# A change to a kernel

A Trainium2 kernel in Tile for eight cores. Each change is traced through the code before it is run; then its result is given, and at the end why.

## The inputs

From the reference program:

~~~python
kernel_name = 'mk_sandwich_d2_jaxref_r8_bed21e'
~~~

The reference program's inputs, by name, type and shape, before any split over the cores:

~~~text
L0_attn_x: bfloat16 [32, 256, 128]
L0_ffn_weight: bfloat16 [128, 128]
L0_ffn_aux_weight1: bfloat16 [128, 128]
L0_ffn_aux_weight2: bfloat16 [128, 128]
L0_ffn_bias: bfloat16 [128]
L1_attn_Wq1: bfloat16 [128, 128]
L1_attn_Wk1: bfloat16 [128, 128]
L1_attn_Wq2: bfloat16 [128, 128]
L1_attn_Wk2: bfloat16 [128, 128]
L1_attn_Wv: bfloat16 [128, 128]
L1_attn_Wout: bfloat16 [128, 128]
L1_ffn_gate_w: bfloat16 [128, 32]
L1_ffn_shared_gate_w: bfloat16 [128, 256]
L1_ffn_shared_up_w: bfloat16 [128, 256]
L1_ffn_shared_down_w: bfloat16 [256, 128]
L1_ffn_routed_gate_w: bfloat16 [32, 128, 256]
L1_ffn_routed_up_w: bfloat16 [32, 128, 256]
L1_ffn_routed_down_w: bfloat16 [32, 256, 128]
~~~

## The kernel

This version passes the check below. Parts that the changes do not touch are left out, as marked.

~~~python
import numpy as np
import concourse.bass as bass
from concourse import mybir
BF = mybir.dt.bfloat16
FH = mybir.dt.float16
F32 = mybir.dt.float32
I32 = mybir.dt.int32
U32 = mybir.dt.uint32
A = mybir.AluOpType
AF = mybir.ActivationFunctionType
AX = mybir.AxisListType
C = 64
NOV = 15
# ... lines 14 to 19 stand in the diff
    c = {}
    inv = 1.0 / 10000.0 ** (np.arange(0, 8, 2, dtype=np.float32) / 8.0)
    fr = np.arange(256, dtype=np.float32)[:, None] * inv[None, :]
    def bf(a):
        import ml_dtypes
        return a.astype(np.float32).astype(ml_dtypes.bfloat16).astype(np.float32)
    cos, sin = bf(np.cos(fr)), bf(np.sin(fr))
    rope = np.zeros((128, 2, 16), np.float32)
    for hf in range(2):
        cc, ss = cos[hf * 128:hf * 128 + 128], sin[hf * 128:hf * 128 + 128]
# ... lines 30 to 42 stand in the diff
    for l in range(256):
        perm[l % 128, l // 128, l % 2, l // 2] = 1
    parts = [("ident", np.eye(128)), ("rope", rope.reshape(128, 32)), ("cmask", p[:, None] <= p[None, :]),
# ... lines 46 to 52 stand in the diff
        off[n] = (o, o + v.shape[1])
        o += v.shape[1]
    return np.ascontiguousarray(np.concatenate([v.astype(np.float32) for _, v in parts], 1).astype(np.float16)), off
def kernel(tc, ins, outs, stop=None):
    nc = tc.nc
    cst, coff = consts()
    v_, g_, s_, t_ = nc.vector, nc.gpsimd, nc.scalar, nc.tensor
    import contextlib
    es = contextlib.ExitStack()
    with es:
        K = es.enter_context(tc.sbuf_pool(name="K", bufs=1))
        x0 = K.tile([128, 8, 128], BF, name="x0")
        xin = ins["L0_attn_x"].rearrange("b (f p) d -> p (b f) d", p=128)
        for q in range(4):
# ... lines 67 to 77 stand in the diff
                  "L1_attn_Wq2", "L1_attn_Wk2", "L1_attn_Wv", "L1_attn_Wout"]):
            wl[n] = K.tile([128, 128], BF, name="w_" + n)
            (nc.sync if i % 2 else nc.scalar).dma_start(wl[n][:], ins[n][:, :])
        bias = K.tile([1, 128], BF, name="bias")
        nc.scalar.dma_start(bias[:], ins["L0_ffn_bias"].rearrange("(o d) -> o d", o=1))
        nc.sync.dma_start(ct[:, c1:c2], cd[:, c1:c2])
        identb = K.tile([128, 128], BF, name="identb")
        g_.tensor_copy(identb[:], identh)
# ... lines 86 to 91 stand in the diff
        sgu = K.tile([128, 2, 256], BF, name="sgu")
        sdw = K.tile([128, 2, 128], BF, name="sdw")
        W = K.tile([128, 32, 768], BF, name="W")
        Wov = K.tile([128, NOV, 768], BF, name="Wov")
        def late_loads(after):
            v_.tensor_copy(W[0:1, :, 0:768:256], after.unsqueeze(2).to_broadcast([1, 32, 3]))
            v_.tensor_copy(ct[0:1, c2:c2 + 1], after[0:1, 0:1])
            nc.sync.dma_start(ct[:, c2:], cd[:, c2:])
            g_.tensor_copy(sid[:], CT["sid"])
            nc.sync.dma_start(gw[:], ins["L1_ffn_gate_w"][:, :])
# ... lines 102 to 104 left out
            for i in range(4):
                e = slice(8 * i, 8 * i + 8)
                nc.sync.dma_start(W[:, e, 0:256], ins["L1_ffn_routed_gate_w"][e].rearrange("e h i -> h e i"))
                nc.sync.dma_start(W[:, e, 256:512], ins["L1_ffn_routed_up_w"][e].rearrange("e h i -> h e i"))
                nc.sync.dma_start(W[:, e, 512:768], ins["L1_ffn_routed_down_w"][e].rearrange("e (p a) h -> p e (a h)", a=2))
        cnt = [0]
        def rstd_of(var, n, scale=1.0):
            cnt[0] += 1
            u = f"rs{cnt[0]}"
            vv = K.tile([128, n], F32, name=u + "v")
            y = K.tile([128, n], F32, name=u + "y")
            q = K.tile([128, n], F32, name=u + "q")
# ... lines 117 to 123 stand in the diff
            return y
        def bn(src, n):
            cnt[0] += 1
            u = f"st{cnt[0]}"
            st = K.tile([128, n, 6], F32, name=u + "s")
            mv = K.tile([128, n, 2], F32, name=u + "m")
            for i in range(n):
                v_.bn_stats(st[:, i, :], src(i))
                v_.bn_aggr(mv[:, i, :], st[:, i, :])
            return mv
        def negmr(mv, r, n):
            cnt[0] += 1
            b = K.tile([128, n], F32, name=f"nm{cnt[0]}")
            v_.scalar_tensor_tensor(b[:], mv[:, :, 0], -1.0, r[:], A.mult, A.mult)
            return b
        def sumsq(src, n):
            cnt[0] += 1
            ss = K.tile([128, n], F32, name=f"ss{cnt[0]}")
            junk = K.tile([128, 128], BF, name=f"jk{cnt[0]}", tag="junk")
            for i in range(n):
                s_.activation(junk[:], src(i), AF.Square, accum_out=ss[:, i:i + 1])
            return ss
        def transp(dst, src, ps, ident, gs=(0, 1), tag="tp"):
            for g in gs:
                pt = ps.tile([128, 512], FH, name="tpf", tag=tag)
                for i in range(4):
                    t_.transpose(pt[:, i * 128:i * 128 + 128], src(g * 4 + i), ident)
                s_.activation(dst[:, g * 512:g * 512 + 512], pt[:], AF.Copy)
        with tc.psum_pool(name="pp", bufs=2) as ps:
            def wT(n, dst):
                pt = ps.tile([128, 128], BF, name="wtp", tag="wtp")
# ... lines 155 to 161 left out
            M = K.tile([128, 128], BF, name="M")
            pt = ps.tile([128, 128], F32, name="wpm", tag="wpm")
            t_.matmul(pt[:], lhsT=W1T[:], rhs=wl["L0_ffn_aux_weight2"][:], start=True, stop=True)
            s_.activation(B1[:], pt[:], AF.Copy)
            pt = ps.tile([128, 128], F32, name="wpm", tag="wpm")
            t_.matmul(pt[:], lhsT=W0T[:], rhs=B1[:], start=True, stop=True)
            s_.activation(M[:], pt[:], AF.Copy)
            Wp = K.tile([128, 640], BF, name="Wp")
            for i, n in enumerate(["Wq1", "Wk1", "Wq2", "Wk2", "Wv"]):
                wT("L1_attn_" + n, Wp[:, i * 128:i * 128 + 128])
            v_.tensor_scalar(Wp[:, 512:640], Wp[:, 512:640], 1.0 / 64.0, None, op0=A.mult)
            WoT = K.tile([128, 128], BF, name="WoT")
            wT("L1_attn_Wout", WoT[:])
            wom = K.tile([128, 1], F32, name="wom")
            v_.tensor_reduce(wom[:], WoT[:], AX.X, A.add)
            v_.tensor_scalar(wom[:], wom[:], 1.0 / 128.0, None, op0=A.mult)
            v_.tensor_scalar(WoT[:], WoT[:], wom[:, 0:1], None, op0=A.subtract)
            WoR = K.tile([128, 8, 128], BF, name="WoR")
            for pr in range(8):
# ... lines 181 to 191 stand in the diff
            r = rstd_of(mv[:, :, 1], 4)
            for i in range(4):
                v_.tensor_scalar(y[:, g * 4 + i, :], x0[:, g * 4 + i, :], mv[:, i, 0:1], r[:, i:i + 1], op0=A.subtract, op1=A.mult)
            mu.append(mv)
        mine = K.tile([128, 16], F32, name="mine")
        for hf in range(2):
            v_.tensor_reduce(mine[:, hf * 8:hf * 8 + 8], y[:].rearrange("p (b f) (h d) -> p f d b h", f=2, d=8)[:, hf], AX.XY, A.add)
        every = K.tile([128, 8, 16], F32, name="every")
        with tc.collective(replica_groups=[list(range(8))], shared_outs=[every[:]], sems=1) as cc:
            (rv,) = cc.sems
# ... lines 202 to 208 stand in the diff
        v_.tensor_scalar(msh[:], msum[:], 1.0 / 512.0, None, op0=A.mult)
        with tc.psum_pool(name="p0", bufs=1) as ps:
            mT = K.tile([8, 256], FH, name="mT")
            pm = ps.tile([8, 256], FH, name="pm")
            for hf in range(2):
                t_.transpose(pm[:, hf * 128:hf * 128 + 128], msh[:, hf * 8:hf * 8 + 8], identh)
            v_.tensor_copy(mT[:], pm[:])
# ... lines 216 to 234 stand in the diff
                v_.tensor_scalar(ex[:, ih, :], ex[:, ih, :], rinv[:, ih:ih + 1], None, op0=A.mult)
            pT = ps.tile([128, 2, 256], FH, name="pT")
# ... lines 237 to 413 stand in the diff
            ov = KM.tile([128, 32], F32, name="ov")
            v_.tensor_scalar(ov[:], ni[:], 0.0, None, op0=A.max)
            oend = KM.tile([128, 32], F32, name="oend")
            v_.tensor_tensor_scan(oend[:], ov[:], ov[:], 0.0, A.add, A.bypass)
# ... lines 418 to 439 stand in the diff
            v_.tensor_scalar(gt[:], rank[:], float(C), None, op0=A.is_ge)
            v_.tensor_tensor(bo[:], bo[:], ba[:], A.subtract)
# ... lines 442 to 493 stand in the diff
                PT = WM.tile([128, 1024], BF, name="PT", tag="PT")
                v_.tensor_scalar(PT[:], srow[:], sid[:, b2:b2 + 1], None, op0=A.is_equal)
                ws = [W[:, b, :] if b < 32 else Wov[:, b - 32, :] for b in range(b2 * 2, b2 * 2 + nb)]
                for bl in range(nb):
                    b = b2 * 2 + bl
                    for j in range(4):
                        off = (j // 2) * 256 + j % 2
                        t_.matmul(pg[:, bl, j, :], lhsT=ws[bl][:, off:off + 255:2], rhs=xgT[:, b * C:b * C + C], start=True, stop=True)
                sg = WM.tile([128, 2, 2, C], BF, name="sgr", tag="sgr")
# ... lines 503 to 508 stand in the diff
                        t_.matmul(pd[64 * bl:64 * bl + 64, :], lhsT=hr[:, bl, a, :], rhs=ws[bl][:, 512 + a * 128:512 + a * 128 + 128],
# ... lines 510 to 523 stand in the diff
            nb = negmr(mv, rr, 4)
            for i in range(4):
                s_.activation(mn[:, r, i, :], mo[r][:, i, :], AF.Identity, scale=rr[:, i:i + 1], bias=nb[:, i:i + 1])
            v_.tensor_tensor(res[:, :, r, :], mn[:, r], x3p[:, r], A.add)
        with tc.collective(replica_groups=[list(range(8))], shared_outs=[allr[:]], sems=1) as cc:
            (rv,) = cc.sems
            cc.remote_dma_broadcast_einops(allr[:], res[:].rearrange("p b r d -> p (b r d)"), remote_sem=rv, repeat="R p f -> S p R f")
            cc.wait_inc(rv, 16, acquire=[allr[:]])
# ... lines 532 to 534 left out
~~~

## The check

Each version is built for the chip and then run in the instruction-level simulator with its race detector on. The run must end, and the outputs must be finite and agree with the reference within bounds. A version can fail by a data race, a semaphore race, a deadlock, NaN or inf, wrong values, a read of memory that it has not written, or a refusal by the build. The simulator fills memory that was never written with NaN and refuses most reads of bytes that still belong to an earlier tile. Tile gives a tile its slot at its first write; tiles of one tag take their slots in the order in which the code first writes them, while other ready work may be reordered; a deadlock over slots is found when the kernel is built. The race detector takes semaphore waits and drains, with what follows from them, as order. Queue order serves between TensorE's matmuls and transposes, except in the row-tile case below; on another engine it does not order a compute instruction's write after an earlier compute instruction's read, whatever the distance. It also counts as data races, when nothing orders them, two engines on one PSUM bank and 32-partition quadrant, reads included; two matmuls from different row tiles of one tiling mode into one bank and quadrant; and two Pool instructions in which different Q7 cores both read or both write the same 16 partitions, the cores being counted from each operand's start partition. A wait on an engine's compute instruction covers its earlier compute instructions. Most reads of SBUF or PSUM bytes last written under another tensor's name are refused, padding included.

## Change 1, to the kernel above

~~~diff
--- before.py
+++ after.py
@@ -14,6 +14,7 @@
 NBLK = 32 + NOV
 S = NBLK * C
 SO = 1536
+LAG = 11.0
 def input_shard_spec():
     return {"L0_attn_x": (("core_a", "core_b", "hbm"), None, None)}
 def consts():
@@ -30,13 +31,11 @@
         rope[:, hf, 0:8] = np.concatenate([cc, cc], 1)
         rope[:, hf, 8:16] = np.concatenate([ss, -ss], 1)
     p = np.arange(128)
-    R = np.zeros((128, 8, 2, 8, 8), np.float32)
     R2 = np.zeros((128, 8, 2, 8, 8), np.float32)
     for pr in range(8):
         for hl in range(2):
             for j in range(8):
                 for d in range(8):
-                    R[(2 * pr + hl) * 8 + j, pr, hl, j, d] = 1
                     R2[(2 * pr + hl) * 8 + d, pr, hl, j, d] = 1
     e = np.arange(32)
     perm = np.zeros((128, 2, 2, 128), np.float32)
@@ -46,7 +45,7 @@
              ("tri", p[:, None] < p[None, :]), ("hm", (p[:, None] // 8) % 4 == np.arange(4)[None, :]),
              ("small", np.concatenate([np.tile((32 - e)[None], (128, 1)), np.tile((e * C)[None], (128, 1)),
                                        np.tile(np.arange(16)[None], (128, 1))], 1)),
-             ("perm", perm.reshape(128, 512)), ("R", R.reshape(128, 1024)), ("R2", R2.reshape(128, 1024)),
+             ("perm", perm.reshape(128, 512)), ("R2", R2.reshape(128, 1024)),
              ("sid", p[:, None] + 128 * np.arange(24)[None, :] - SO), ("iota", np.tile((np.arange(S) - SO)[None], (128, 1)))]
     off, o = {}, 0
     for n, v in parts:
@@ -67,11 +66,11 @@
             (nc.scalar if q % 2 else nc.sync).dma_start(x0[:, 2 * q:2 * q + 2, :], xin[:, 2 * q:2 * q + 2, :])
         ct = K.tile([128, cst.shape[1]], FH, name="ct")
         cd = nc.inline_tensor(cst, name="cst")
-        c1 = coff["R"][0]
+        c1 = coff["R2"][0]
         c2 = coff["sid"][0]
         nc.sync.dma_start(ct[:, 0:c1], cd[:, 0:c1])
         CT = {n: ct[:, lo:hi] for n, (lo, hi) in coff.items()}
-        identh, rope, cmask, tri, hmh, small, Rm, R2 = (CT[n] for n in ["ident", "rope", "cmask", "tri", "hm", "small", "R", "R2"])
+        identh, rope, cmask, tri, hmh, small, R2 = (CT[n] for n in ["ident", "rope", "cmask", "tri", "hm", "small", "R2"])
         perm = CT["perm"].rearrange("p (f r t) -> p f r t", f=2, r=2)
         wl = {}
         for i, n in enumerate(["L0_ffn_weight", "L0_ffn_aux_weight1", "L0_ffn_aux_weight2", "L1_attn_Wq1", "L1_attn_Wk1",
@@ -86,6 +85,9 @@
         hm = K.tile([128, 4], F32, name="hmf")
         g_.tensor_copy(hm[:], hmh)
         sid = K.tile([128, 24], F32, name="sidf")
+        cm4 = K.tile([128, 4, 128], BF, name="cm4")
+        for a in range(4):
+            g_.tensor_copy(cm4[:, a, :], cmask)
         ones = K.tile([128, 128], BF, name="ones")
         g_.memset(ones[:], 1.0)
         gw = K.tile([128, 32], BF, name="gw")
@@ -117,7 +119,7 @@
             v_.tensor_scalar(vv[:], var, float(scale), 1e-5, op0=A.mult, op1=A.add)
             v_.tensor_scalar(y[:].bitcast(I32), vv[:].bitcast(I32), 1, None, op0=A.logical_shift_right)
             v_.tensor_scalar(y[:].bitcast(I32), y[:].bitcast(I32), -1.0, float(0x5F3759DF), op0=A.mult, op1=A.add)
-            for _ in range(3):
+            for _ in range(2):
                 v_.scalar_tensor_tensor(q[:], y[:], -0.5, y[:], A.mult, A.mult)
                 v_.tensor_tensor(q[:], q[:], vv[:], A.mult)
                 v_.scalar_tensor_tensor(y[:], q[:], 1.5, y[:], A.add, A.mult)
@@ -181,11 +183,8 @@
                 pt = ps.tile([128, 128], F32, name="wpm", tag="wpm")
                 t_.matmul(pt[:], lhsT=R2[:, pr * 128:pr * 128 + 128], rhs=WoT[:], start=True, stop=True)
                 s_.activation(WoR[:, pr, :], pt[:], AF.Copy)
-        el = contextlib.ExitStack()
-        KL = el.enter_context(tc.sbuf_pool(name="KL", bufs=1))
-        y = KL.tile([128, 8, 128], FH, name="y")
-        xc = KL.tile([128, 8, 128], F32, name="xc")
-        x1 = K.tile([128, 8, 128], F32, name="x1")
+        y = K.tile([128, 8, 128], FH, name="y")
+        xb = [K.tile([128, 2, 128], F32, name=f"xb{b}") for b in range(4)]
         mu = []
         for g in range(2):
             mv = bn(lambda i: x0[:, g * 4 + i, :], 4)
@@ -202,7 +201,9 @@
             cc.remote_dma_broadcast_einops(every[:], mine[:], remote_sem=rv, repeat="R p f -> S p R f")
             cc.wait_inc(rv, 16, acquire=[every[:]])
         for i in range(8):
-            g_.tensor_scalar(xc[:, i, :], x0[:, i, :], mu[i // 4][:, i % 4, 0:1], None, op0=A.subtract)
+            g_.tensor_scalar(xb[i // 2][:, i % 2, :], x0[:, i, :], mu[i // 4][:, i % 4, 0:1], None, op0=A.subtract)
+        dum = K.tile([1, 8], F32, name="dum")
+        g_.memset(dum[:], 0.0)
         msum = K.tile([128, 16], F32, name="msum")
         v_.tensor_reduce(msum[:], every[:].rearrange("p r c -> p c r"), AX.X, A.add)
         msh = K.tile([128, 16], FH, name="msh")
@@ -216,19 +217,20 @@
             pang = ps.tile([128, 2, 256], F32, name="pang")
             for ih in range(2):
                 t_.matmul(pang[:, ih, :], lhsT=mT[:, ih * 128:ih * 128 + 128], rhs=mT[:], start=True, stop=True)
-            ang = KL.tile([128, 2, 256], F32, name="ang")
+            ang = K.tile([128, 2, 256], F32, name="ang")
             v_.tensor_scalar(ang[:], pang[:], float(np.pi), float(-np.pi), op0=A.min, op1=A.max)
             s_.activation(ang[:], ang[:], AF.Sin, scale=0.5)
+            s_.activation(dum[0:1, 0:2], dum[0:1, 0:2], AF.Exp)
             late_loads(msum[0:1, 0:1].to_broadcast([1, 32]))
-            lg = KL.tile([128, 2, 256], F32, name="lg")
+            lg = K.tile([128, 2, 256], F32, name="lg")
             v_.tensor_tensor(lg[:], ang[:], ang[:], A.mult)
             mx = K.tile([128, 2], F32, name="mx")
-            v_.tensor_reduce(mx[:], lg[:], AX.X, A.max)
-            v_.tensor_scalar(mx[:], mx[:], -1.0, None, op0=A.mult)
-            ex = KL.tile([128, 2, 256], FH, name="ex")
+            v_.tensor_reduce(mx[:], lg[:], AX.X, A.max, negate=True)
+            ex = K.tile([128, 2, 256], FH, name="ex")
             rsum = K.tile([128, 2], F32, name="rsum")
             for ih in range(2):
                 s_.activation(ex[:, ih, :], lg[:, ih, :], AF.Exp, bias=mx[:, ih:ih + 1], accum_out=rsum[:, ih:ih + 1])
+            s_.activation(dum[0:1, 2:4], dum[0:1, 2:4], AF.Silu)
             rinv = K.tile([128, 2], F32, name="rinv")
             v_.reciprocal(rinv[:], rsum[:])
             for ih in range(2):
@@ -237,177 +239,232 @@
             for ih in range(2):
                 for jh in range(2):
                     t_.transpose(pT[:, jh, ih * 128:ih * 128 + 128], ex[:, ih, jh * 128:jh * 128 + 128], identh)
-            eT = KL.tile([128, 2, 256], FH, name="eT")
+            eT = K.tile([128, 2, 256], FH, name="eT")
             s_.activation(eT[:], pT[:], AF.Copy)
-            yv = y[:].rearrange("p (b f) d -> p b f d", f=2)
-            for g in range(2):
-                po = [ps.tile([128, 2, 128], F32, name=f"po{g}{ih}") for ih in range(2)]
-                for ih in range(2):
-                    for jh in range(2):
-                        t_.matmul(po[ih][:], lhsT=eT[:, jh, ih * 128:ih * 128 + 128], rhs=yv[:, 2 * g:2 * g + 2, jh, :], start=jh == 0, stop=jh == 1)
-                src = lambda i: po[i % 2][:, i // 2, :]
-                mv = bn(src, 4)
-                r = rstd_of(mv[:, :, 1], 4)
-                for i in range(4):
-                    v_.scalar_tensor_tensor(x1[:, g * 4 + i, :], src(i), r[:, i:i + 1], xc[:, g * 4 + i, :], A.mult, A.add)
-        x2 = K.tile([128, 8, 128], F32, name="x2")
-        n1 = KL.tile([128, 8, 128], FH, name="n1")
-        n1T = KL.tile([128, 1024], FH, name="n1T")
-        th = KL.tile([128, 8, 128], F32, name="th")
-        with tc.psum_pool(name="p1", bufs=2) as ps:
-            for g in range(2):
-                tl = lambda i: slice(g * 4 + i, g * 4 + i + 1)
-                ss = sumsq(lambda i: x1[:, g * 4 + i, :], 4)
-                r = rstd_of(ss[:], 4, 1.0 / 128.0)
-                for i in range(4):
-                    s_.activation(n1[:, g * 4 + i, :], x1[:, g * 4 + i, :], AF.Copy, scale=r[:, i:i + 1])
-                transp(n1T, lambda i: n1[:, i, :], ps, identh, gs=(g,))
-                ph = ps.tile([128, 512], F32, name="ph", tag="ph")
-                for i in range(4):
-                    o = ph[:, i * 128:i * 128 + 128]
-                    t_.matmul(o, lhsT=n1T[:, (g * 4 + i) * 128:(g * 4 + i) * 128 + 128], rhs=M[:], start=True, stop=False)
-                    t_.matmul(o, lhsT=ones[0:1, :], rhs=bias[:], start=False, stop=True)
-                s_.activation(th[:, g * 4:g * 4 + 4, :], ph[:].rearrange("p (a d) -> p a d", a=4), AF.Tanh)
-                mv = bn(lambda i: th[:, g * 4 + i, :], 4)
-                r = rstd_of(mv[:, :, 1], 4)
-                nb = negmr(mv, r, 4)
-                for i in range(4):
-                    s_.activation(th[:, g * 4 + i, :], th[:, g * 4 + i, :], AF.Identity, scale=r[:, i:i + 1], bias=nb[:, i:i + 1])
-                v_.tensor_tensor(x2[:, g * 4:g * 4 + 4, :], th[:, g * 4:g * 4 + 4, :], x1[:, g * 4:g * 4 + 4, :], A.add)
-        el.close()
-        x3 = K.tile([128, 8, 128], F32, name="x3")
-        n2 = K.tile([128, 8, 128], FH, name="n2")
-        zT = K.tile([128, 1024], FH, name="zT")
-        for g in range(2):
-            ss = sumsq(lambda i: x2[:, g * 4 + i, :], 4)
-            r = rstd_of(ss[:], 4, 1.0 / 128.0)
-            for i in range(4):
-                s_.activation(n2[:, g * 4 + i, :], x2[:, g * 4 + i, :], AF.Copy, scale=r[:, i:i + 1])
-        with tc.sbuf_pool(name="ka", bufs=1) as KA, tc.sbuf_pool(name="wa", bufs=2) as WP:
-            q2T = KA.tile([128, 1024], FH, name="q2T")
-            k1T = KA.tile([128, 1024], FH, name="k1T")
-            q1T = KA.tile([128, 1024], FH, name="q1T")
-            vv = KA.tile([128, 8, 128], FH, name="vv")
-            qr = KA.tile([128, 8, 512], FH, name="qr")
-            with tc.psum_pool(name="p2", bufs=2) as ps:
-                transp(zT, lambda i: n2[:, i, :], ps, identh)
-                for i in range(8):
-                    pq = ps.tile([128, 512], F32, name="pq", tag="pq")
-                    pv = ps.tile([128, 128], F32, name="pv", tag="pv")
-                    t_.matmul(pq[:], lhsT=zT[:, i * 128:i * 128 + 128], rhs=Wp[:, 0:512], start=True, stop=True)
-                    t_.matmul(pv[:], lhsT=zT[:, i * 128:i * 128 + 128], rhs=Wp[:, 512:640], start=True, stop=True)
-                    q0 = WP.tile([128, 64, 8], FH, name="q0", tag="q0")
-                    s_.activation(q0[:].rearrange("p a d -> p (a d)"), pq[:], AF.Copy)
-                    s_.activation(vv[:, i, :], pv[:], AF.Copy)
-                    r = rope[:, (i % 2) * 16:(i % 2) * 16 + 16]
-                    q3 = WP.tile([128, 64, 8], FH, name="q3", tag="q3")
-                    qo = qr[:, i, :].rearrange("p (a d) -> p a d", d=8)
-                    v_.tensor_tensor(qo, q0[:], r[:, 0:8].unsqueeze(1).to_broadcast([128, 64, 8]), A.mult)
-                    v_.tensor_tensor(q3[:, :, 0:4], q0[:, :, 4:8], r[:, 8:12].unsqueeze(1).to_broadcast([128, 64, 4]), A.mult)
-                    v_.tensor_tensor(q3[:, :, 4:8], q0[:, :, 0:4], r[:, 12:16].unsqueeze(1).to_broadcast([128, 64, 4]), A.mult)
-                    v_.tensor_tensor(qo, qo, q3[:], A.add)
-                transp(q1T, lambda i: qr[:, i, 0:128], ps, identh)
-                transp(k1T, lambda i: qr[:, i, 128:256], ps, identh)
-                transp(q2T, lambda i: qr[:, i, 256:384], ps, identh)
-            q1bd = KA.tile([128, 4, 1024], FH, name="q1bd")
-            for hh in range(4):
-                v_.tensor_scalar(q1bd[:, hh, :], q1T[:], hm[:, hh:hh + 1], None, op0=A.mult)
-            q2r = KA.tile([128, 8, 1024], BF, name="q2r")
-            with tc.psum_pool(name="p3", bufs=2) as ps:
-                for pr in range(8):
-                    for g in range(2):
-                        pr_ = ps.tile([128, 512], F32, name="prep", tag="prep")
-                        t_.matmul(pr_[:], lhsT=Rm[:, pr * 128:pr * 128 + 128], rhs=q2T[:, g * 512:g * 512 + 512], start=True, stop=True)
-                        s_.activation(q2r[:, pr, g * 512:g * 512 + 512], pr_[:], AF.Copy)
-            Sf = [KA.tile([128, 16, 64], BF, name=f"Sf{i}") for i in range(2)]
-            for x in Sf:
-                g_.memset(x[:], 0.0)
-            with tc.psum_pool(name="p4", bufs=1) as ps:
-                for i in range(8):
-                    hf = i % 2
-                    tk = slice(i * 128, i * 128 + 128)
-                    KV = WP.tile([128, 16, 8, 8], BF, name="KV", tag="KV")
-                    k2 = qr[:, i, 384:512].rearrange("p (h j) -> p h j", j=8)
-                    vi = vv[:, i, :].rearrange("p (h d) -> p h d", d=8)
-                    g_.tensor_tensor(KV[:], k2.unsqueeze(3).to_broadcast([128, 16, 8, 8]),
-                                     vi.unsqueeze(2).to_broadcast([128, 16, 8, 8]), A.mult)
-                    KVf = KV[:].rearrange("p h j d -> p (h j d)")
-                    s1m = WP.tile([128, 16, 128], BF, name="s1m", tag="s1m")
-                    for a in range(4):
-                        pst = ps.tile([128, 512], F32, name=f"ps{a}", tag=f"ps{a}")
-                        t_.matmul(pst[:], lhsT=k1T[32 * a:32 * a + 32, tk], rhs=q1bd[32 * a:32 * a + 32, :, tk], start=True, stop=True, tile_position=(32 * a, 0))
-                        v_.tensor_tensor(s1m[:, 4 * a:4 * a + 4, :], pst[:].rearrange("p (h q) -> p h q", h=4),
-                                         cmask[:].unsqueeze(1).to_broadcast([128, 4, 128]), A.mult)
-                    if hf == 0:
-                        psS = ps.tile([128, 256], F32, name="psS", tag="psS")
-                        for a in range(4):
-                            t_.matmul(psS[32 * a:32 * a + 32, :], lhsT=qr[:, i, 128 + 32 * a:128 + 32 * a + 32], rhs=KVf[:, 256 * a:256 * a + 256],
-                                      start=True, stop=True, tile_position=(0, 32 * a))
-                        Sfb = Sf[(i // 2) % 2]
-                        for a in range(4):
-                            rs_ = slice(32 * a, 32 * a + 32)
-                            v_.tensor_tensor(Sfb[rs_, 4 * a:4 * a + 4, :], psS[rs_, :].rearrange("p (h e) -> p h e", h=4),
-                                             hm[rs_, :].unsqueeze(2).to_broadcast([32, 4, 64]), A.mult)
-                    ZQ = WP.tile([128, 8, 128], BF, name="ZQ", tag="ZQ")
-                    for g in range(2):
-                        pz = ps.tile([128, 4, 128], F32, name=f"pz{g}", tag=f"pz{g}")
-                        for pl in range(4):
-                            pr = g * 4 + pl
-                            if hf == 1:
-                                t_.matmul(pz[:, pl, :], lhsT=Sfb[:, 2 * pr:2 * pr + 2, :].rearrange("p h e -> p (h e)"),
-                                          rhs=q1T[:, tk], start=True, stop=False, skip_group_check=True)
-                            for hl in range(2):
-                                h = pr * 2 + hl
-                                t_.matmul(pz[64 * hl:64 * hl + 64, pl, :], lhsT=KVf[:, h * 64:h * 64 + 64], rhs=s1m[:, h, :],
-                                          start=hf == 0, stop=True, tile_position=(0, 64 * hl), skip_group_check=True)
-                        v_.tensor_tensor(ZQ[:, g * 4:g * 4 + 4, :], pz[:], q2r[:, g * 4:g * 4 + 4, tk], A.mult)
-                    po = ps.tile([128, 128], F32, name="pw", tag="pw")
-                    for pr in range(8):
-                        t_.matmul(po[:], lhsT=ZQ[:, pr, :], rhs=WoR[:, pr, :], start=pr == 0, stop=pr == 7)
-                    mv = bn(lambda _: po[:], 1)
-                    r = rstd_of(mv[:, :, 1], 1)
-                    v_.scalar_tensor_tensor(x3[:, i, :], po[:], r[:, 0:1], x2[:, i, :], A.mult, A.add)
+        yv = y[:].rearrange("p (b f) d -> p b f d", f=2)
         KM = es.enter_context(tc.sbuf_pool(name="KM", bufs=1))
-        tn = KM.tile([128, 8, 128], FH, name="tn")
-        tT = KM.tile([128, 1024], FH, name="tT")
-        for g in range(2):
-            ss = sumsq(lambda i: x3[:, g * 4 + i, :], 4)
-            r = rstd_of(ss[:], 4, 1.0 / 128.0)
-            for i in range(4):
-                s_.activation(tn[:, g * 4 + i, :], x3[:, g * 4 + i, :], AF.Copy, scale=r[:, i:i + 1])
-        xf = KM.tile([128, 8, 128], FH, name="xf")
-        for i in range(8):
-            g_.tensor_scalar(xf[:, i, :], x3[:, i, :], mu[i // 4][:, i % 4, 0:1], None, op0=A.add)
         lmax = KM.tile([128, 8], F32, name="lmax")
         oh = KM.tile([128, 8, 32], BF, name="oh")
-        ohw = KM.tile([128, 8, 32], F32, name="ohw")
         em = KM.tile([128, 8], F32, name="em")
         rank = KM.tile([128, 8], F32, name="rank")
         slot = KM.tile([128, 8], F32, name="slot")
         hs = KM.tile([128, 2, 1024], BF, name="hs")
         x3p = KM.tile([128, 2, 4, 128], F32, name="x3p")
         srow = KM.tile([128, 1024], FH, name="srow")
-        WM = es.enter_context(tc.sbuf_pool(name="wm", bufs=3))
-        pmo = es.enter_context(tc.psum_pool(name="pmo", bufs=1))
-        mo = [pmo.tile([128, 4, 128], F32, name=f"mo{r}") for r in range(2)]
-        b32 = lambda ap: ap.unsqueeze(2).to_broadcast([128, 8, 32])
+        tn = KM.tile([128, 8, 128], FH, name="tn")
+        ptot = [None]
+        def stream(b, PS, WP, pc):
+            X = xb[b]
+            tb = slice(b * 256, b * 256 + 256)
+            m_ = lambda shape, dt=F32: PS.tile(shape, dt, name="m", tag="m", bufs=2)
+            w_ = lambda n, shape, dt=FH, bufs=2: WP.tile(shape, dt, name=n, tag=n, bufs=bufs)
+            def zln(n):
+                ss = w_("ss", [128, 2], F32, 4)
+                junk = w_("junk", [128, 128], BF)
+                for i in range(2):
+                    s_.activation(junk[:], X[:, i, :], AF.Square, accum_out=ss[:, i:i + 1])
+                yield 0.7
+                r = rstd_of(ss[:], 2, 1.0 / 128.0)
+                yield 0.9
+                o = tn[:, 2 * b:2 * b + 2, :] if n == "tn" else w_(n, [128, 2, 128])
+                for i in range(2):
+                    s_.activation(o[:, i, :], X[:, i, :], AF.Copy, scale=r[:, i:i + 1])
+                yield 0.7
+                pt = m_([128, 256], FH)
+                for i in range(2):
+                    t_.transpose(pt[:, i * 128:i * 128 + 128], o[:, i, :], identh)
+                yield 0.4
+                oT = w_(n + "T", [128, 256])
+                s_.activation(oT[:], pt[:], AF.Copy)
+                yield 0.5
+                return oT
+            po = m_([128, 2, 128])
+            for ih in range(2):
+                for jh in range(2):
+                    t_.matmul(po[:, ih, :], lhsT=eT[:, jh, ih * 128:ih * 128 + 128], rhs=yv[:, b, jh, :], start=jh == 0, stop=jh == 1)
+            yield 0.5
+            ss = w_("ss", [128, 2], F32, 4)
+            junk = w_("junk", [128, 128], BF)
+            for i in range(2):
+                s_.activation(junk[:], po[:, i, :], AF.Square, accum_out=ss[:, i:i + 1])
+            yield 0.7
+            r = rstd_of(ss[:], 2, 1.0 / 128.0)
+            for i in range(2):
+                v_.scalar_tensor_tensor(X[:, i, :], po[:, i, :], r[:, i:i + 1], X[:, i, :], A.mult, A.add)
+            yield 1.3
+            n1T = yield from zln("n1")
+            ph = m_([128, 2, 128])
+            for i in range(2):
+                t_.matmul(ph[:, i, :], lhsT=n1T[:, i * 128:i * 128 + 128], rhs=M[:], start=True, stop=False)
+                t_.matmul(ph[:, i, :], lhsT=ones[0:1, :], rhs=bias[:], start=False, stop=True)
+            yield 0.4
+            th = w_("th", [128, 2, 128], F32)
+            s_.activation(th[:], ph[:], AF.Tanh)
+            yield 0.5
+            mv = bn(lambda i: th[:, i, :], 2)
+            r = rstd_of(mv[:, :, 1], 2)
+            nb = negmr(mv, r, 2)
+            yield 1.4
+            for i in range(2):
+                s_.activation(th[:, i, :], th[:, i, :], AF.Identity, scale=r[:, i:i + 1], bias=nb[:, i:i + 1])
+            yield 0.6
+            v_.tensor_tensor(X[:], th[:], X[:], A.add)
+            yield 0.4
+            zT = yield from zln("n2")
+            pqs = []
+            q0 = w_("q0", [128, 2, 512])
+            vv = w_("vv", [128, 2, 128])
+            for i in range(2):
+                pq = m_([128, 512])
+                t_.matmul(pq[:], lhsT=zT[:, i * 128:i * 128 + 128], rhs=Wp[:, 0:512], start=True, stop=True)
+                yield 0.3
+                s_.activation(q0[:, i, :], pq[:], AF.Copy)
+                yield 0.3
+            pv = m_([128, 2, 128])
+            for i in range(2):
+                t_.matmul(pv[:, i, :], lhsT=zT[:, i * 128:i * 128 + 128], rhs=Wp[:, 512:640], start=True, stop=True)
+            yield 0.2
+            s_.activation(vv[:], pv[:], AF.Copy)
+            yield 0.3
+            qr = w_("qr", [128, 2, 512])
+            KV = [w_(f"KV{i}", [128, 16, 8, 8], BF) for i in range(2)]
+            for i in range(2):
+                rp = rope[:, i * 16:i * 16 + 16]
+                q3 = w_("q3", [128, 64, 8])
+                qi = q0[:, i, :].rearrange("p (a d) -> p a d", d=8)
+                qo = qr[:, i, :].rearrange("p (a d) -> p a d", d=8)
+                v_.tensor_tensor(qo, qi, rp[:, 0:8].unsqueeze(1).to_broadcast([128, 64, 8]), A.mult)
+                v_.tensor_tensor(q3[:, :, 0:4], qi[:, :, 4:8], rp[:, 8:12].unsqueeze(1).to_broadcast([128, 64, 4]), A.mult)
+                v_.tensor_tensor(q3[:, :, 4:8], qi[:, :, 0:4], rp[:, 12:16].unsqueeze(1).to_broadcast([128, 64, 4]), A.mult)
+                v_.tensor_tensor(qo, qo, q3[:], A.add)
+                k2 = qr[:, i, 384:512].rearrange("p (h j) -> p h j", j=8)
+                vi = vv[:, i, :].rearrange("p (h d) -> p h d", d=8)
+                g_.tensor_tensor(KV[i][:], k2.unsqueeze(3).to_broadcast([128, 16, 8, 8]),
+                                 vi.unsqueeze(2).to_broadcast([128, 16, 8, 8]), A.mult)
+                yield 1.2
+            pt = m_([128, 3, 256], FH)
+            for n in range(3):
+                for i in range(2):
+                    t_.transpose(pt[:, n, i * 128:i * 128 + 128], qr[:, i, n * 128:n * 128 + 128], identh)
+            yield 0.5
+            qT = w_("qT", [128, 3, 256])
+            s_.activation(qT[:], pt[:], AF.Copy)
+            yield 0.8
+            q1T, k1T, q2T = qT[:, 0, :], qT[:, 1, :], qT[:, 2, :]
+            q2r = w_("q2r", [128, 8, 256])
+            for pr in range(8):
+                nc.sync.dma_start(q2r[:, pr, :], q2T[16 * pr:16 * pr + 16, :].unsqueeze(1).to_broadcast([16, 8, 256]))
+            q1bd = w_("q1bd", [128, 4, 256])
+            for hh in range(4):
+                v_.tensor_scalar(q1bd[:, hh, :], q1T, hm[:, hh:hh + 1], None, op0=A.mult)
+            yield 0.6
+            Sb = None
+            pw = None
+            for i in range(2):
+                tk = slice(i * 128, i * 128 + 128)
+                KVf = KV[i][:].rearrange("p h j d -> p (h j d)")
+                s1m = w_("s1m", [128, 16, 128], BF)
+                for a in range(4):
+                    pst = PS.tile([128, 4, 128], F32, name="s", tag="s", bufs=3)
+                    t_.matmul(pst[:], lhsT=k1T[32 * a:32 * a + 32, tk], rhs=q1bd[32 * a:32 * a + 32, :, tk], start=True, stop=True, tile_position=(32 * a, 0))
+                    o = s1m[:, 4 * a:4 * a + 4, :]
+                    if a == 3:
+                        v_.tensor_tensor(o, pst[:], cm4[:], A.mult)
+                    else:
+                        s1c = w_("s1c", [128, 4, 128], BF, 3)
+                        s_.activation(s1c[:], pst[:], AF.Copy)
+                        (g_ if a == 0 else v_).tensor_tensor(o, s1c[:], cm4[:], A.mult)
+                    yield 0.5
+                if i == 0:
+                    psS = m_([128, 256])
+                    for a in range(4):
+                        t_.matmul(psS[32 * a:32 * a + 32, :], lhsT=qr[:, 0, 128 + 32 * a:128 + 32 * a + 32], rhs=KVf[:, 256 * a:256 * a + 256],
+                                  start=True, stop=True, tile_position=(0, 32 * a))
+                    Sb = w_("Sb", [128, 256], BF)
+                    s_.activation(Sb[:], psS[:], AF.Copy)
+                    yield 0.5
+                ZQ = w_("ZQ", [128, 8, 128], BF)
+                for g in range(2):
+                    pz = PS.tile([128, 4, 128], F32, name="z", tag="z", bufs=2)
+                    for pl in range(4):
+                        pr = g * 4 + pl
+                        for hl in range(2):
+                            h = pr * 2 + hl
+                            o = pz[64 * hl:64 * hl + 64, pl, :]
+                            if i == 1:
+                                a, hh = h // 4, h % 4
+                                t_.matmul(o, lhsT=Sb[32 * a:32 * a + 32, hh * 64:hh * 64 + 64], rhs=q1bd[32 * a:32 * a + 32, hh, tk],
+                                          start=True, stop=False, tile_position=(32 * a, 64 * hl), skip_group_check=True)
+                            t_.matmul(o, lhsT=KVf[:, h * 64:h * 64 + 64], rhs=s1m[:, h, :],
+                                      start=i == 0, stop=True, tile_position=(0, 64 * hl), skip_group_check=True)
+                    v_.tensor_tensor(ZQ[:, g * 4:g * 4 + 4, :], pz[:], q2r[:, g * 4:g * 4 + 4, tk], A.mult)
+                    yield 1.2
+                pw = m_([128, 128])
+                for pr in range(8):
+                    t_.matmul(pw[:], lhsT=ZQ[:, pr, :], rhs=WoR[:, pr, :], start=pr == 0, stop=pr == 7)
+                yield 0.8
+                ss = w_("ss", [128, 2], F32, 4)
+                junk = w_("junk", [128, 128], BF)
+                s_.activation(junk[:], pw[:], AF.Square, accum_out=ss[:, 0:1])
+                r = rstd_of(ss[:, 0:1], 1, 1.0 / 128.0)
+                v_.scalar_tensor_tensor(X[:, i, :], pw[:], r[:, 0:1], X[:, i, :], A.mult, A.add)
+                yield 1.0
+            tT = yield from zln("tn")
+            xf = w_("xf", [128, 2, 128])
+            for i in range(2):
+                ti = 2 * b + i
+                g_.tensor_scalar(xf[:, i, :], X[:, i, :], mu[ti // 4][:, ti % 4, 0:1], None, op0=A.add)
+            pl = m_([128, 2, 32])
+            for i in range(2):
+                t_.matmul(pl[:, i, :], lhsT=tT[:, i * 128:i * 128 + 128], rhs=gw[:], start=True, stop=True)
+            yield 0.3
+            two = slice(2 * b, 2 * b + 2)
+            b32 = lambda ap: ap.unsqueeze(2).to_broadcast([128, 2, 32])
+            b2_ = lambda ap: ap.unsqueeze(1).to_broadcast([128, 2, 32])
+            ohw = w_("ohw", [128, 2, 32], F32)
+            v_.tensor_reduce(lmax[:, two], pl[:], AX.X, A.max)
+            v_.tensor_tensor(ohw[:], pl[:], b32(lmax[:, two]), A.is_equal)
+            v_.tensor_tensor(ohw[:], ohw[:], b2_(small[:, 0:32]), A.mult)
+            v_.tensor_reduce(em[:, two], ohw[:], AX.X, A.max)
+            v_.tensor_tensor(oh[:, two, :], b32(em[:, two]), b2_(small[:, 0:32]), A.is_equal)
+            yield 0.7
+            for i in range(2):
+                ti = 2 * b + i
+                t_.matmul(pc[:, ti, :], lhsT=tri, rhs=oh[:, ti, :], start=True, stop=ti == 0, skip_group_check=True)
+                for j in range(ti):
+                    t_.matmul(pc[:, ti, :], lhsT=ones[:], rhs=oh[:, j, :], start=False, stop=j == ti - 1, skip_group_check=True)
+            if b == 3:
+                for j in range(8):
+                    t_.matmul(pc[:, 8, :], lhsT=ones[:], rhs=oh[:, j, :], start=j == 0, stop=j == 7, skip_group_check=True)
+            yield 0.4
+            v_.tensor_tensor(ohw[:], pc[:, two, :], oh[:, two, :], A.mult)
+            v_.tensor_reduce(rank[:, two], ohw[:], AX.X, A.add)
+            yield 0.3
+            if b == 3:
+                slots(pc)
+                yield 0
+            pg = m_([128, 2, 256])
+            pu = m_([128, 2, 256])
+            for a in range(2):
+                t_.matmul(pg[:, a, :], lhsT=sgu[:, 0, a::2], rhs=tT[:], start=True, stop=True)
+                t_.matmul(pu[:, a, :], lhsT=sgu[:, 1, a::2], rhs=tT[:], start=True, stop=True)
+            yield 0.5
+            sg = w_("sg", [128, 2, 256], BF)
+            s_.activation(sg[:], pg[:], AF.Silu)
+            yield 0.5
+            v_.tensor_tensor(hs[:, :, tb], pu[:], sg[:], A.mult)
+            yield 0.5
+            pp = m_([128, 2, 128])
+            for r in range(2):
+                for hf in range(2):
+                    t_.matmul(pp[:, r, :], lhsT=perm[:, hf, r, :], rhs=xf[:, hf, :], start=hf == 0, stop=hf == 1)
+            s_.activation(x3p[:, :, b, :], pp[:], AF.Copy)
+            yield 0.5
         b8 = lambda ap: ap.unsqueeze(1).to_broadcast([128, 8, 32])
-        with tc.psum_pool(name="p5", bufs=1) as ps:
-            transp(tT, lambda i: tn[:, i, :], ps, identh)
-            pl = ps.tile([128, 8, 32], F32, name="pl")
-            for i in range(8):
-                t_.matmul(pl[:, i, :], lhsT=tT[:, i * 128:i * 128 + 128], rhs=gw[:], start=True, stop=True)
-            v_.tensor_reduce(lmax[:], pl[:], AX.X, A.max)
-            v_.tensor_tensor(ohw[:], pl[:], b32(lmax[:]), A.is_equal)
-            v_.tensor_tensor(ohw[:], ohw[:], b8(small[:, 0:32]), A.mult)
-            v_.tensor_reduce(em[:], ohw[:], AX.X, A.max)
-            v_.tensor_tensor(oh[:], b32(em[:]), b8(small[:, 0:32]), A.is_equal)
-            pc = ps.tile([128, 9, 32], F32, name="pc")
-            for i in range(9):
-                if i < 8:
-                    t_.matmul(pc[:, i, :], lhsT=tri, rhs=oh[:, i, :], start=True, stop=i == 0, skip_group_check=True)
-                for j in range(i):
-                    t_.matmul(pc[:, i, :], lhsT=ones[:], rhs=oh[:, j, :], start=i == 8 and j == 0, stop=j == i - 1, skip_group_check=True)
+        sloth = KM.tile([128, 8], FH, name="sloth")
+        sc = KM.tile([128, 8], F32, name="sc")
+        def slots(pc):
+            ohw = KM.tile([128, 8, 32], F32, name="ohw8")
             ni = KM.tile([128, 32], I32, name="ni")
             v_.tensor_scalar(ni[:], pc[:, 8, :], -1.0, None, op0=A.add)
             v_.tensor_scalar(ni[:], ni[:], 6, None, op0=A.arith_shift_right)
@@ -418,22 +475,9 @@
             bb = KM.tile([128, 32], F32, name="bb")
             v_.tensor_tensor(bb[:], oend[:], ov[:], A.subtract)
             v_.tensor_scalar(bb[:], bb[:], 31.0, float(C), op0=A.add, op1=A.mult)
-            ge = KM.tile([1, NOV, 32], F32, name="ge")
-            v_.tensor_tensor(ge[:], oend[0:1].unsqueeze(1).to_broadcast([1, NOV, 32]),
-                             small[0:1, 64:64 + NOV].unsqueeze(2).to_broadcast([1, NOV, 32]), A.is_le)
-            oe = KM.tile([1, NOV], F32, name="oe")
-            v_.tensor_reduce(oe[:], ge[:], AX.X, A.add)
-            oei = KM.tile([1, NOV], I32, name="oei")
-            v_.tensor_scalar(oei[:], oe[:], 31.0, None, op0=A.min)
-            for b in range(NOV):
-                er = nc.sync.value_load(oei[0:1, b:b + 1], min_val=0, max_val=31)
-                nc.sync.dma_start(Wov[:, b, :], W[:, bass.ds(er, 1), :].rearrange("p a c -> p (a c)"))
-            v_.tensor_tensor(ohw[:], pc[:, 0:8, :], oh[:], A.mult)
-            v_.tensor_reduce(rank[:], ohw[:], AX.X, A.add)
             ba = KM.tile([128, 8], F32, name="ba")
             bo = KM.tile([128, 8], F32, name="bo")
-            v_.tensor_tensor(ohw[:], oh[:], b8(small[:, 32:64]), A.mult)
-            v_.tensor_reduce(ba[:], ohw[:], AX.X, A.add)
+            v_.tensor_scalar(ba[:], em[:], -float(C), 32.0 * C, op0=A.mult, op1=A.add)
             v_.tensor_tensor(ohw[:], oh[:], b8(bb[:]), A.mult)
             v_.tensor_reduce(bo[:], ohw[:], AX.X, A.add)
             gt = KM.tile([128, 8], F32, name="gt")
@@ -442,52 +486,44 @@
             v_.tensor_tensor(bo[:], bo[:], gt[:], A.mult)
             v_.tensor_tensor(bo[:], bo[:], ba[:], A.add)
             v_.scalar_tensor_tensor(slot[:], bo[:], float(-SO), rank[:], A.add, A.add)
-            sloth = KM.tile([128, 8], FH, name="sloth")
-            v_.tensor_copy(sloth[:], slot[:])
-            sc = KM.tile([128, 8], F32, name="sc")
             s_.activation(sc[:], lmax[:], AF.Tanh, scale=0.5)
             v_.tensor_scalar(sc[:], sc[:], 0.5, 0.5, op0=A.mult, op1=A.add)
-            for g in range(2):
-                for a in range(2):
-                    pg = ps.tile([128, 512], F32, name="pg", tag="pg")
-                    pu = ps.tile([128, 512], F32, name="pu", tag="pu")
-                    t_.matmul(pg[:], lhsT=sgu[:, 0, a::2], rhs=tT[:, g * 512:g * 512 + 512], start=True, stop=True)
-                    t_.matmul(pu[:], lhsT=sgu[:, 1, a::2], rhs=tT[:, g * 512:g * 512 + 512], start=True, stop=True)
-                    sg = WM.tile([128, 512], BF, name="sg", tag="sg")
-                    s_.activation(sg[:], pg[:], AF.Silu)
-                    v_.tensor_tensor(hs[:, a, g * 512:g * 512 + 512], pu[:], sg[:], A.mult)
-            for r in range(2):
-                pp = ps.tile([128, 512], F32, name="pperm", tag="pg")
-                for hf in range(2):
-                    t_.matmul(pp[:], lhsT=perm[:, hf, r, :], rhs=xf[:].rearrange("p (b f) d -> p b f d", f=2)[:, :, hf, :], start=hf == 0, stop=hf == 1)
-                s_.activation(x3p[:, r].rearrange("p b d -> p (b d)"), pp[:], AF.Copy)
-            for r in range(2):
-                for b in range(4):
-                    for a in range(2):
-                        t_.matmul(mo[r][:, b, :], lhsT=hs[:, a, b * 256 + r:b * 256 + 256:2], rhs=sdw[:, a, :],
-                                  start=a + b == 0, stop=False, skip_group_check=True)
-            for g in range(2):
-                pp = ps.tile([128, 512], F32, name="psrow", tag="pu")
-                for i in range(4):
-                    t_.matmul(pp[:, i * 128:i * 128 + 128], lhsT=sloth[:, g * 4 + i:g * 4 + i + 1].to_broadcast([128, 128]), rhs=identh, start=True, stop=True)
-                s_.activation(srow[:, g * 512:g * 512 + 512], pp[:], AF.Copy)
-        xgT = KM.tile([128, S], FH, name="xgT")
-        with tc.psum_pool(name="p6", bufs=1) as ps:
-            px = [ps.tile([128, 512], F32, name=f"px{k}") for k in range(6)]
-            for i in range(8):
-                P = WM.tile([128, S], FH, name="P", tag="P")
-                v_.tensor_scalar(P[:], CT["iota"], slot[:, i:i + 1], sc[:, i:i + 1], op0=A.is_equal, op1=A.mult)
-                for k in range(6):
-                    n = min(512, S - k * 512)
-                    t_.matmul(px[k][:, 0:n], lhsT=tn[:, i, :], rhs=P[:, k * 512:k * 512 + n], start=i == 0, stop=i == 7)
-            for k in range(6):
+            v_.tensor_copy(sloth[:], slot[:])
+            ge = KM.tile([1, NOV, 32], F32, name="ge")
+            v_.tensor_tensor(ge[:], oend[0:1].unsqueeze(1).to_broadcast([1, NOV, 32]),
+                             small[0:1, 64:64 + NOV].unsqueeze(2).to_broadcast([1, NOV, 32]), A.is_le)
+            oe = KM.tile([1, NOV], F32, name="oe")
+            v_.tensor_reduce(oe[:], ge[:], AX.X, A.add)
+            oei = KM.tile([1, NOV], I32, name="oei")
+            v_.tensor_scalar(oei[:], oe[:], 31.0, None, op0=A.min)
+            for q in range(NOV):
+                er = nc.sync.value_load(oei[0:1, q:q + 1], min_val=0, max_val=31)
+                nc.sync.dma_start(Wov[:, q, :], W[:, bass.ds(er, 1), :].rearrange("p a c -> p (a c)"))
+        with tc.sbuf_pool(name="wp", bufs=2) as WP, tc.psum_pool(name="pa", bufs=1) as PS:
+            pc = PS.tile([128, 9, 32], F32, name="pc")
+            heap = [(LAG * b, b, stream(b, PS, WP, pc)) for b in range(4)]
+            while heap:
+                tm, b, gen = heap.pop(heap.index(min(heap, key=lambda e: e[:2])))
+                try:
+                    dur = next(gen)
+                    heap.append((tm + dur, b, gen))
+                except StopIteration:
+                    pass
+        WM = es.enter_context(tc.sbuf_pool(name="wm", bufs=3))
+        pmo = es.enter_context(tc.psum_pool(name="pmo", bufs=1))
+        mo = [pmo.tile([128, 4, 128], F32, name=f"mo{r}") for r in range(2)]
+        KF = es.enter_context(tc.sbuf_pool(name="KF", bufs=1))
+        xgT = KF.tile([128, S], FH, name="xgT")
+        with tc.psum_pool(name="p7", bufs=2) as ps:
+            def dispatch(k):
                 n = min(512, S - k * 512)
-                if k % 2:
-                    s_.activation(xgT[:, k * 512:k * 512 + n], px[k][:, 0:n], AF.Copy)
-                else:
-                    v_.tensor_copy(xgT[:, k * 512:k * 512 + n], px[k][:, 0:n])
-        with tc.psum_pool(name="p7", bufs=2) as ps:
-            for b2 in range((NBLK + 1) // 2):
+                px = ps.tile([128, 512], F32, name="px", tag="px")
+                for i in range(8):
+                    P = WM.tile([128, 512], FH, name="P", tag="P", bufs=8)
+                    v_.tensor_scalar(P[:, 0:n], CT["iota"][:, k * 512:k * 512 + n], slot[:, i:i + 1], sc[:, i:i + 1], op0=A.is_equal, op1=A.mult)
+                    t_.matmul(px[:, 0:n], lhsT=tn[:, i, :], rhs=P[:, 0:n], start=i == 0, stop=i == 7)
+                s_.activation(xgT[:, k * 512:k * 512 + n], px[:, 0:n], AF.Copy)
+            def blocks(b2):
                 nb = 2 if b2 * 2 + 1 < NBLK else 1
                 ns = 64 * nb
                 pg = ps.tile([128, 2, 4, C], F32, name="pgu", tag="pg")
@@ -503,6 +539,7 @@
                 hr = WM.tile([128, 2, 2, C], BF, name="hr", tag="hr")
                 s_.activation(sg[:, 0:nb], pg[:, 0:nb, 0:2, :], AF.Silu)
                 v_.tensor_tensor(hr[:, 0:nb], pg[:, 0:nb, 2:4, :], sg[:, 0:nb], A.mult)
+                yield
                 pd = ps.tile([128, 128], F32, name="pd", tag="pd")
                 for bl in range(nb):
                     for a in range(2):
@@ -510,14 +547,38 @@
                                   start=a == 0, stop=a == 1, tile_position=(0, 64 * bl))
                 yb = WM.tile([128, 128], BF, name="yb", tag="yb")
                 s_.activation(yb[0:ns, :], pd[0:ns, :], AF.Copy)
+                yield
                 last = b2 == (NBLK + 1) // 2 - 1
                 for r in range(2):
                     for b in range(4):
                         t_.matmul(mo[r][:, b, :], lhsT=PT[0:ns, b * 256 + r:b * 256 + 256:2], rhs=yb[0:ns, :],
                                   start=False, stop=last, skip_group_check=True)
-        res = KM.tile([128, 4, 2, 128], BF, name="res")
-        allr = KM.tile([128, 8, 1024], BF, name="allr")
-        mn = KM.tile([128, 2, 4, 128], F32, name="mn")
+                yield
+            dispatch(0)
+            for g in range(2):
+                pp = ps.tile([128, 512], F32, name="psrow", tag="pg")
+                for i in range(4):
+                    t_.matmul(pp[:, i * 128:i * 128 + 128], lhsT=sloth[:, g * 4 + i:g * 4 + i + 1].to_broadcast([128, 128]), rhs=identh, start=True, stop=True)
+                s_.activation(srow[:, g * 512:g * 512 + 512], pp[:], AF.Copy)
+            for r in range(2):
+                for b in range(4):
+                    for a in range(2):
+                        t_.matmul(mo[r][:, b, :], lhsT=hs[:, a, b * 256 + r:b * 256 + 256:2], rhs=sdw[:, a, :],
+                                  start=a + b == 0, stop=False, skip_group_check=True)
+            nk, live = (S + 511) // 512, []
+            npair = (NBLK + 1) // 2
+            for b2 in range(npair + 2):
+                if b2 % 4 == 0 and b2 // 4 + 1 < nk:
+                    dispatch(b2 // 4 + 1)
+                if b2 < npair:
+                    live.append(blocks(b2))
+                live = [g for g in live if next(g, 1) is None]
+            for g in live:
+                for _ in g:
+                    pass
+        res = KF.tile([128, 4, 2, 128], BF, name="res")
+        allr = KF.tile([128, 8, 1024], BF, name="allr")
+        mn = KF.tile([128, 2, 4, 128], F32, name="mn")
         for r in range(2):
             mv = bn(lambda i: mo[r][:, i, :], 4)
             rr = rstd_of(mv[:, :, 1], 4)
~~~

### Trace

1. The hunks, in order.
- `LAG = 11.0` is added. The `R` constant goes, so `c1` becomes the offset of `R2`.
- `cm4`, four copies of the causal mask, is built on Pool.
- Newton trips go from 3 to 2.
- Pool `KL` goes. `y`, `ang`, `lg`, `ex` and `eT` move to `K`, and `xc`/`x1`/`x2`/`x3` become four `xb` tiles.
- `dum` gets activations that touch tables early. `mx` uses `negate=True`.
- Phases p0 (tail) to p5 become a generator `stream(b, ...)`. Four run interleaved over the PSUM tags `m` (2), `s` (3), `z` (2) and tile `pc`.
- `q2r` is filled by DMA, and the state matmul uses 32-row tiles of `Sb`.
- `slots` holds the routing.
- The dispatch and expert loop becomes a three-stage pipeline on tags `px`, `pg`, `pd`. `KF` holds `xgT`, `res`, `allr`, `mn`.

2. Constants. Widths are 128+32+128+128+4+80+512 = 1012, so `c1` = 1012. `R2` ends at 2036, which is `c2`. The three DMAs `0:c1`, `c1:c2`, `c2:` cover every column, and `perm` lies below `c1`. `cm4` reads `cmask` from the first DMA's range. Closed.

3. PSUM space. During the streams the count is m 2 + s 3 + z 2 + pc 1 = 8 banks, and `p0` has closed. The largest `m` tile is `[128,2,256]` F32, 2048 bytes; `pt` is 3·256·2 = 1536. Later `pmo` takes 2, and px, pg, pd take 2 each, which is 8. It fits exactly.

4. SBUF space. `K` is near 113 KB: W 49152, Wov 23040, ct 10136, the rest small. `KM` is near 17 KB. `wp` is 29696·2 + 3072 + 128, about 62.6 KB. The sum is about 193 KB against 208 KiB, so there is room. The later phase has KF near 28 KB and wm near 18 KB, which is less.

5. Can the slots of `m` deadlock? Stream-local times from the yields: po 0–1.2, pt 4.8–5.2, ph 5.7–6.1, pt 11.3–11.7, pq 12.2–12.5 and 12.8–13.1, pv 13.4–13.6, pt 16.3–16.8, psS 20.2, pw 23.1–23.9 and 29.3–30.1, pt 33.4–33.8, pl 34.3–34.6, pg/pu 36–37, pp 37.5. At global time 33.4 three overlap: stream 3's po (33–34.2), stream 2's pt (33.3–33.7) and stream 0's pt (33.4–33.8). Stream 0's transpose waits for stream 2's `s_.activation(oT[:], pt[:], AF.Copy)`, which needs only an `n2T` slot. Stream 3's po release needs `junk` and `ss`, whose earlier tiles do not depend on stream 0's pt. No cycle.

6. Long-lived tags with two slots. `KV0` is written at local 13.9, and its last read is near 21.9. Stream b+2 writes it at 22+13.9 = 35.9, after stream b's last use. `q1bd` lives to about 28 and `qT` to about 26; they are taken again at 40 and 38.8. `s1m` is written at 18.2 and 24.9; stream 1's first is at 29.2, after stream 0's second has its reads issued at 26.9 and 28.1. Closed.

7. `q2r`. The old matrix put row (2pr+hl)·8+j on partition hl·64+j·8+d. The DMA source `q2T[16 * pr:16 * pr + 16, :].unsqueeze(1).to_broadcast([16, 8, 256])` puts row 16pr+s on partitions 8s to 8s+7, with s = 8hl+j. That is the same map. Both sides are FH, so HWDGE needs no cast; step 0 lies in a later dim of the source, and a source may repeat. The shapes differ in rank, [128,256] against [16,8,256], with 32768 elements each; whether the builder takes that is not shown.

8. State values. `psS` block a holds four heads in columns. `Sb[32a:32a+32, hh*64:...]` times `q1bd[..., hh, tk]` keeps only rows where (p//8)%4 equals hh, so the mask moved from the state to the query. Equal to before.

9. `pz` flags, i = 1. For each `o`, the Sb matmul has start and clears the bank over 64 partitions. The KVf matmul then adds. The next `pl` clears bits of finished columns only, and data stays. Closed.

10. `pz` row tiles. For g = 0, pl 0,1 give a = 0 and pl 2,3 give a = 1: row tiles 0 and 32 write the same bank and quadrants. Does that count as a collision? The Trainium skill's PSUM page says different row tiles cannot access one bank at once. Between (a=0, hl=0, pl=1) and (a=1, hl=0, pl=2) the code issues the KVf matmul of hl=0, pl=1 at `tile_position=(0, 64 * hl)` with 128 rows. It uses every row group of that column half, belongs to another tiling mode, and writes the same `o`. The two Sb matmuls can overlap only by passing a matmul that occupies both their tiles, and the Trainium skill's TensorE page says matmuls start and complete in program order. The chain orders them, if the detector takes queue order across modes. That is the residual doubt.

11. `pst` row tiles. a = 0 and a = 3 may share a bank through tag `s` with 3 slots. The slot passes only after the ACT or Vector read, a semaphore wait. Closed.

12. Norms. `po` and `pw` now use sum of squares without a mean: `y` rows are centred, and `WoT` has `wom` subtracted, so the means are zero up to rounding. Two Newton trips leave about 5e-6 relative error. Harmless.

13. Routing. `em` is 32−e, so `em·(−64)+2048` is e·64, as `ba` was. `slots` runs in stream 3 at 69.0; stream 2's `rank` is at 57.7. `pc[:, 8, :]` is written by stream 3 before. Each `pc` group finishes before the next start.

14. Pipeline. Iteration b2 runs stage 3 of b2−2, stage 2 of b2−1, stage 1 of b2, so three `PT` slots suffice. `dispatch(b2 // 4 + 1)` fills up to 512 columns a group ahead, up to k = 5 at b2 = 16. `range(npair + 2)` ends with stage 3 of pair 23, which carries `last`. The `mo` start precedes all block adds.

15. Engines. Pool's `s1m` multiply has all operands in SBUF. `dum` is set before its in-place activations. PSUM is read by ACT and Vector only.

16. Weighing: no certain fault emerged. The riskiest new access is the pair of row tiles in `pz`, closed by the interposed KVf matmul; next is the rank mismatch of the `q2r` DMA. The forecast is a pass, with a PSUM race as the main alternative.

Verdict before the run: it passes the check (chance of passing: 62 in 100).

### Result

The version failed with a data race.

~~~text
concourse.bass_interp.WorkerRaceCondition: Worker process crashed during simulation: 1 (exit code 1), 2 (exit code 1), 3 (exit code 1), 4 (exit code 1), 5 (exit code 1), 6 (exit code 1), 7 (exit code 1), 8 (exit code 1)
Worker 1 raised bass_rust.PsumBankConflict: PSUM bank conflict (core 0): PE WRITE(z_785) and the earlier PE WRITE(z_785) both use PSUM bank 6, partitions 0-31, and nothing orders them: the earlier instruction is PE instruction #190 and engine PE is only synchronized with PE instructions through #164. PSUM collision: two Tensor Engine matmuls from different row tiles (stationary operands at SBUF partitions 0 and 32, tiling mode 32x64) write the same PSUM bank quadrant (partitions 0-63 and 0-63) without ordering. The PE array runs different row tiles of one tiling mode concurrently; on trn2 this [cut]
Prior Instruction I-790 :  PE Matmult out=[dt.float32@z_785_set+128:[[512, 64], [1, 128]]] in=[dt.float16@q1bd_589_set+640:[[1024, 32], [1, 128]], dt.bfloat16@Sb_625_set+128:[[256, 32], [1, 64]]] start_tensor_calc=True stop_tensor_calc=False tile_size=(32, 64) tile_position=(0, 0) ldweights=False  layer=timed_kernel
Current Instruction I-794 :  PE Matmult out=[dt.float32@z_785_set+256:[[512, 64], [1, 128]]] in=[dt.float16@q1bd_589_set+32896:[[1024, 32], [1, 128]], dt.bfloat16@Sb_625_set+8192:[[256, 32], [1, 64]]] start_tensor_calc=True stop_tensor_calc=False tile_size=(32, 64) tile_position=(32, 0) ldweights=False  layer=timed_kernel
Prior Instruction Traceback:
File "kernel.py", line 508, in kernel
dur = next(gen)
File "kernel.py", line 396, in stream
t_.matmul(o, lhsT=Sb[32 * a:32 * a + 32, hh * 64:hh * 64 + 64], rhs=q1bd[32 * a:32 * a + 32, hh, tk],
~~~

## Trying a fix

The message, cut before its end, names two state matmuls of stream 0, i = 1, g = 0. I-790 writes `z_785` at +128: pl = 1, hl = 0, h = 2, hence a = 0, row tile 0. I-794 writes at +256: pl = 2, h = 4, a = 1, row tile 32. One `[128, 4, 128]` `pz` fills bank 6 with four pairs, which span two values of a. Step 10 saw this and closed it by the KVf matmul between them, but that has another tiling mode, and only PE instructions through #164 count as synchronized. The line that set it off is the `Sb[32 * a:32 * a + 32, ...]` matmul. A repair must keep each bank to one a between semaphore waits. Two pairs per `pz` do so for both values of g and keep the 32-row state.

~~~diff
--- before.py
+++ after.py
@@ -385,8 +385,8 @@
                     yield 0.5
                 ZQ = w_("ZQ", [128, 8, 128], BF)
-                for g in range(2):
-                    pz = PS.tile([128, 4, 128], F32, name="z", tag="z", bufs=2)
-                    for pl in range(4):
-                        pr = g * 4 + pl
+                for g in range(4):
+                    pz = PS.tile([128, 2, 128], F32, name="z", tag="z", bufs=2)
+                    for pl in range(2):
+                        pr = g * 2 + pl
                         for hl in range(2):
                             h = pr * 2 + hl
@@ -398,6 +398,6 @@
                             t_.matmul(o, lhsT=KVf[:, h * 64:h * 64 + 64], rhs=s1m[:, h, :],
                                       start=i == 0, stop=True, tile_position=(0, 64 * hl), skip_group_check=True)
-                    v_.tensor_tensor(ZQ[:, g * 4:g * 4 + 4, :], pz[:], q2r[:, g * 4:g * 4 + 4, tk], A.mult)
-                    yield 1.2
+                    v_.tensor_tensor(ZQ[:, g * 2:g * 2 + 2, :], pz[:], q2r[:, g * 2:g * 2 + 2, tk], A.mult)
+                    yield 0.6
                 pw = m_([128, 128])
                 for pr in range(8):
~~~

Each `pz` now holds heads 4g to 4g+3, so a = g throughout. The next tile in its slot waits for the Vector read, which waits for all its matmuls; tag `s` already passes banks between row tiles that way. PSUM stays at 8 banks, since a half-filled tile is padded to one. The yields sum to 2.4 as before. The main risks are the KVf matmul adding to a bank after a 32-row one, and a later fault that the stop hid. Chance of passing: 77 in 100.

The patched version passed the check.

The run confirms that one value of a per `pz` ends the conflict, though not on a chip, where the patched version was not run. It cures the fault and keeps the 32-row state. It gives up the four-pair `pz` at i = 0 too, where no `Sb` matmul runs, which adds slot waits. "A repair must keep each bank to one a" is too strong: a zero-padded, 128-row `Sb` would also serve.

## Why change 1 failed

The rule comes from the check: queue order serves between TensorE instructions, except across row tiles, and two matmuls from different row tiles of one tiling mode in one bank and quadrant are a race when nothing orders them. Tile adds no order beyond the queue there. Before the change the state matmul took all 128 rows of `Sfb`, so different row tiles did not meet in a `pz` bank.

The Trainium skill's PSUM page measures errors or wrong sums for such writes. Whether the 128-row matmul issued between them prevents overlap on a chip is not run and not settled.

The trace in hindsight. Step 10 went wrong. It found the exact pair, then closed it, leaving only a doubt about the detector, with "The two Sb matmuls can overlap only by passing a matmul that occupies both their tiles".

That assumed that queue order becomes protection across row tiles when a matmul of another mode lies between. Program order of starts and ends is not exclusion: the same TensorE page shows row tiles starting about 4 ns apart and running together. No semaphore wait stood between the two: the `v_.tensor_tensor` on `pz` came only after all four `pl`. Counting `h // 4` over one `pz`, as the step did, was enough.

Step 11 rightly rested on the reads that free a slot. Step 16 repeated the false closure. Step 7's rank mismatch was no fault: the patched version keeps that DMA.

To carry over. When a change splits a matmul over 32-row tiles, count which row tiles write each PSUM bank and quadrant before a wait; an interposed TensorE matmul of another tiling mode does not count as that wait for the detector.
